# A change to a kernel

A Trainium2 kernel in Tile for eight cores. Each change is traced through the code before it is run; then its result is given, and at the end why.

## The inputs

From the reference program:

~~~python
kernel_name = 'mk_decoder_preln_d1_seqx_r4_8a57bb'
~~~

The reference program's inputs, by name, type and shape, before any split over the cores:

~~~text
x: bfloat16 [8, 100, 512]
ctx_2048: bfloat16 [8, 361, 512]
L0_attn_w_qkv: bfloat16 [1536, 512]
L0_attn_b_qkv: bfloat16 [1536]
L0_attn_w_out: bfloat16 [512, 512]
L0_attn_b_out: bfloat16 [512]
L0_xattn_Wq: bfloat16 [512, 512]
L0_xattn_bq: bfloat16 [512]
L0_xattn_Wk: bfloat16 [512, 512]
L0_xattn_bk: bfloat16 [512]
L0_xattn_Wv: bfloat16 [512, 512]
L0_xattn_bv: bfloat16 [512]
L0_xattn_Wo: bfloat16 [512, 512]
L0_xattn_bo: bfloat16 [512]
L0_ffn_gate_w: bfloat16 [8, 512]
L0_ffn_gate_b: bfloat16 [8]
L0_ffn_W1: bfloat16 [8, 256, 512]
L0_ffn_W2: bfloat16 [8, 512, 256]
L0_ffn_W3: bfloat16 [8, 256, 512]
L0_ffn_Ws1: bfloat16 [256, 512]
L0_ffn_Ws2: bfloat16 [512, 256]
L0_ffn_Ws3: bfloat16 [256, 512]
~~~

## The kernel

This version passes the check below.

~~~python
import math
import concourse.bass as bass
import concourse.tile as tile
from concourse import mybir
from concourse.kernels.custom_comms.operand import DstId, remote_transfer
from concourse.libnrt import (
    TRN2_NUM_CORES_PER_NODE,
    PhysicalAddress,
    get_dma_mask_from_physical,
    logical_to_physical_core_id,
)
BF = mybir.dt.bfloat16
F32 = mybir.dt.float32
ALU = mybir.AluOpType
ACT = mybir.ActivationFunctionType
AX = mybir.AxisListType
ET = mybir.EngineType
T = 100
C = 361
CP = 363
D = 512
E = 8
NEG = -1.0e30
EPS = 1e-5
LIMIT = 1.0e17
SC = 1.0 / math.sqrt(32.0)
KC = [(0, 121), (121, 120), (241, 120)]
BAT = ("core_a", "core_b", "hbm")
def input_shard_spec():
    return {"x": (BAT, None, None), "ctx_2048": (BAT, None, None)}
def gather_to_rank0(tc, everyA, everyB, mine):
    n = TRN2_NUM_CORES_PER_NODE
    def phys(lg, node4):
        return logical_to_physical_core_id(lg, node4, trn_type="TRN2")
    alike = all(phys(lg, 0) == phys(lg, 1) for lg in range(n))
    with tc.collective(replica_groups=[list(range(8))], shared_outs=[everyA[:], everyB[:]], sems=2) as cc:
        for arm in tc.SwitchCoreId([ET.Pool], n=n if alike else 4 * n):
            lg = arm.logical % n
            rank = lg % 8
            ids = [phys(lg - rank + r, arm.node_id_4) for r in range(8)]
            masks = [get_dma_mask_from_physical(p, ids[0]) for p in ids]
            pa = PhysicalAddress.from_phys(ids[0])
            cc.remote_dma_fused(
                [
                    remote_transfer(
                        dst_ids=[DstId(rid=pa.rid, pnc=pa.pnc)],
                        dma_engine_mask=masks[rank],
                        remote_sem=cc.sems[rank // 4].sem,
                        src=mine[:],
                        dst=(everyA, everyB)[rank // 4][:, rank % 4, :],
                    )
                ]
            )
            if rank == 0:
                for h, dst in enumerate((everyA, everyB)):
                    n_eng = sum(bin(m).count("1") for m in masks[4 * h : 4 * h + 4])
                    cc.wait_inc(cc.sems[h], n_eng, acquire=[dst[:]])
def kernel(tc, ins, outs):
    nc = tc.nc
    out = outs[0]
    ins = {k: (v[:] if len(v.shape) == 1 else v[:, :] if len(v.shape) == 2 else v[:, :, :]) for k, v in ins.items()}
    with (
        tc.sbuf_pool(name="w", bufs=1) as wp,
        tc.sbuf_pool(name="sb", bufs=1) as sb,
        tc.sbuf_pool(name="rot", bufs=2) as rot,
        tc.psum_pool(name="ps", bufs=1) as ps,
    ):
        ops = []
        def at(t, fn):
            ops.append((t, len(ops), fn))
        cnt = [0]
        def bk(shape, dt=F32):
            return pst("b", shape, dt, 6)
        def pst(tag, shape, dt=F32, bufs=1):
            cnt[0] += 1
            return ps.tile(shape, dt, name=f"{tag}{cnt[0]}", tag=tag, bufs=bufs)
        def mm(o, l, r, st, sp=False):
            nc.tensor.matmul(o, lhsT=l, rhs=r, start=st, stop=sp, skip_group_check=True)
        def rg(t, g):
            return t[32 * g : 32 * g + 32]
        def wtile(name, rows, cols):
            return wp.tile([128, cols // 128, rows], BF, name=name)
        P = {}
        with tc.manual_schedule(engines={ET.PE, ET.Activation, ET.DVE, ET.Pool, ET.SP}):
            x = sb.tile([T, D], BF, name="x")
            nc.sync.dma_start(out=x[:], in_=ins["x"][0])
            def wT(name, src, rows, cols, eng=nc.sync):
                t = wtile(name, rows, cols)
                eng.dma_start_transpose(out=t[:], in_=src)
                return t
            wk = wT("wk", ins["L0_attn_w_qkv"][512:1024, :], 512, 512)
            nc.scalar.preload_act_table_set("natural_log_exp_and_others")
            wq = wT("wq", ins["L0_attn_w_qkv"][0:512, :], 512, 512)
            ctx = sb.tile([121, 3, D], BF, name="ctx")
            wv = wT("wv", ins["L0_attn_w_qkv"][1024:1536, :], 512, 512)
            wo = wT("wo", ins["L0_attn_w_out"], 512, 512)
            xk = wT("xk", ins["L0_xattn_Wk"], 512, 512)
            xq = wT("xq", ins["L0_xattn_Wq"], 512, 512)
            xv = wT("xv", ins["L0_xattn_Wv"], 512, 512)
            xo = wT("xo", ins["L0_xattn_Wo"], 512, 512)
            ws1 = wT("ws1", ins["L0_ffn_Ws1"], 256, 512)
            ws3 = wT("ws3", ins["L0_ffn_Ws3"], 256, 512)
            ws2 = wT("ws2", ins["L0_ffn_Ws2"], 512, 256)
            w1, w3, w2, w2n = {}, {}, {}, {}
            order = [nc.alloc_registers(f"order{k}", engines=[ET.SP]) for k in range(E)]
            nsp = nc.alloc_registers("n_sp", engines=[ET.SP])
            def slot_load(k):
                e = bass.ds(P["order", k], 1)
                if k >= 3:
                    w2n[k] = wp.tile([128, 4, 256], BF, name=f"w2n_{k}")
                    nc.sync.dma_start(out=w2n[k][:], in_=ins["L0_ffn_W2"][e].rearrange("a (c p) i -> p (a c) i", p=128))
                w1[k] = wT(f"w1_{k}", ins["L0_ffn_W1"][e].rearrange("a i d -> (a i) d"), 256, 512)
                w3[k] = wT(f"w3_{k}", ins["L0_ffn_W3"][e].rearrange("a i d -> (a i) d"), 256, 512)
                if k < 3:
                    w2[k] = wT(f"w2_{k}", ins["L0_ffn_W2"][e].rearrange("a d i -> (a d) i"), 512, 256)
            ident = sb.tile([128, 128], BF, name="ident")
            nc.gpsimd.memset(ident[:], 1.0)
            nc.gpsimd.affine_select(
                out=ident[:], in_=ident[:], compare_op=ALU.is_equal, fill=0.0, base=0,
                pattern=[[-1, 128]], channel_multiplier=1,
            )
            ones = sb.tile([128, 128], BF, name="ones")
            nc.vector.memset(ones[:], 1.0)
            zeros = sb.tile([128, D], BF, name="zeros")
            nc.vector.memset(zeros[:], 0.0)
            B1 = sb.tile([128, D], BF, name="B1")
            nc.vector.memset(B1[:], 0.0)
            B = sb.tile([128, D], BF, name="B")
            nc.vector.memset(B[:], 0.0)
            gb = sb.tile([128, E], BF, name="gb")
            nc.gpsimd.dma_start(out=gb[:], in_=ins["L0_ffn_gate_b"].partition_broadcast(128))
            iop = sb.tile([128, 1], mybir.dt.int32, name="iop")
            nc.gpsimd.iota(iop[:], pattern=[[0, 1]], base=0, channel_multiplier=1)
            nc.gpsimd.dma_start(out=B1[0:3, :], in_=ins["L0_attn_b_qkv"].rearrange("(a n) -> a n", a=3))
            nc.gpsimd.dma_start(out=B1[3:4, :], in_=ins["L0_attn_b_out"].rearrange("(a n) -> a n", a=1))
            mkq = sb.tile([T, T], BF, name="mkq")
            nc.gpsimd.memset(mkq[:], 0.0)
            nc.gpsimd.affine_select(
                out=mkq[:], in_=mkq[:], compare_op=ALU.is_ge, fill=NEG, base=0,
                pattern=[[1, T]], channel_multiplier=-1,
            )
            ctxT = sb.tile([128, 4, CP], BF, name="ctxT")
            hot32 = sb.tile([128, T], BF, name="hot32")
            mine = sb.tile([128, D], BF, name="mine")
            everyA = sb.tile([128, 4, D], BF, name="everyA")
            everyB = sb.tile([128, 4, D], BF, name="everyB")
            gw = sb.tile([8, D], BF, name="gw")
            def ctxload(j):
                o, n = KC[j]
                nc.gpsimd.dma_start(out=ctx[0:n, j, :], in_=ins["ctx_2048"][0, o : o + n, :])
            def bload(row, nm):
                nc.gpsimd.dma_start(out=B[row : row + 1, :], in_=ins[nm].rearrange("(a n) -> a n", a=1))
            bload(5, "L0_xattn_bo")
            nc.gpsimd.memset(hot32[:], 0.0)
            nc.gpsimd.memset(hot32[32:33, :], 1.0)
            ctxload(0)
            bload(32, "L0_xattn_bq")
            nc.gpsimd.memset(mine[:], 0.0)
            ctxload(1)
            nc.gpsimd.memset(ctxT[:, :, 241:242], 0.0)
            nc.gpsimd.memset(ctxT[:, :, 362:363], 0.0)
            ctxload(2)
            nc.gpsimd.dma_start(out=gw[:], in_=ins["L0_ffn_gate_w"])
            bvB = sb.tile([121, D], BF, name="bvB")
            bm4 = sb.tile([128, 4], F32, name="bm4")
            nc.vector.tensor_reduce(
                out=bm4[:], in_=ident[:].rearrange("p (g c) -> p g c", g=4), axis=AX.X, op=ALU.add
            )
            bm = sb.tile([128, 4, T], BF, name="bm")
            nc.vector.tensor_copy(out=bm[:], in_=bm4[:].unsqueeze(2).to_broadcast([128, 4, T]))
            sel8 = sb.tile([128, 8, 128], BF, name="sel8")
            nc.vector.tensor_copy(out=sel8[:], in_=ident[:, 0:8].unsqueeze(2).to_broadcast([128, 8, 128]))
            gtop = sb.tile([128, E], F32, name="gtop")
            gidx = sb.tile([128, E], mybir.dt.uint32, name="gidx")
            gidf = sb.tile([128, E], F32, name="gidf")
            iopf = sb.tile([128, 1], F32, name="iopf")
            gcan = sb.tile([128, E], F32, name="gcan")
            gnf = sb.tile([128, 1], F32, name="gnf")
            gn = sb.tile([128, 1], mybir.dt.int32, name="gn")
            selE = sb.tile([128, E], BF, name="selE")
            def experts_order():
                nc.vector.max(out=gtop[:], in_=gb[:])
                nc.vector.tensor_scalar(
                    out=gcan[:], in0=gtop[:], scalar1=1.01, scalar2=gtop[:, 1:2], op0=ALU.add, op1=ALU.is_ge
                )
                nc.vector.tensor_reduce(out=gnf[:], in_=gcan[:], axis=AX.X, op=ALU.add)
                nc.vector.tensor_copy(out=gn[:], in_=gnf[:])
                nc.vector.max_index(out=gidx[:], in_max=gtop[:], in_values=gb[:])
            at(5.5, experts_order)
            def slot_sel():
                nc.gpsimd.tensor_copy(out=gidf[:], in_=gidx[:])
                nc.gpsimd.tensor_copy(out=iopf[:], in_=iop[:])
                nc.gpsimd.tensor_scalar(out=selE[:], in0=gidf[:], scalar1=iopf[:], scalar2=None, op0=ALU.is_equal)
            at(11.0, slot_sel)
            at(11.1, lambda: (nc.gpsimd.memset(everyA[:], 0.0), nc.gpsimd.memset(everyB[:], 0.0)))
            at(11.2, lambda: nc.gpsimd.dma_start(out=bvB[:], in_=ins["L0_xattn_bv"].partition_broadcast(121)))
            nreg = nc.alloc_registers("n", engines=[ET.PE, ET.Activation, ET.DVE, ET.Pool, ET.SP])
            by_eng = {r.engine: r for r in nreg}
            def n_load(eng):
                nc.reg_load(by_eng[eng], gn[0:1, 0:1])
            at(5.6, lambda: n_load(ET.Activation))
            at(21.99, lambda: n_load(ET.PE))
            at(15.35, lambda: n_load(ET.DVE))
            at(15.2, lambda: n_load(ET.Pool))
            def sp_regs():
                nc.reg_load([next(iter(r)) for r in order], gidx[0:1, 0:8])
                n_load(ET.SP)
                for k in range(E):
                    P["order", k] = nc.snap(order[k], engines=[ET.SP], donate=True, min_val=0, max_val=E - 1)
                slot_load(0)
                slot_load(1)
            at(10.0, sp_regs)
            st = sb.tile([T, 6], F32, name="st")
            mv = sb.tile([T, 2], F32, name="mv")
            l1 = sb.tile([T, 1], F32, name="l1")
            rs1 = sb.tile([T, 1], F32, name="rs1")
            xn = sb.tile([T, D], BF, name="xn")
            xT = sb.tile([128, 4, T], BF, name="xT")
            def f():
                nc.vector.bn_stats(out=st[:], in_=x[:])
                nc.vector.bn_aggr(out=mv[:], in_=st[:])
                nc.scalar.activation(l1[:], mv[:, 1:2], ACT.Ln, bias=EPS)
                nc.scalar.activation(rs1[:], l1[:], ACT.Exp, scale=-0.5)
                nc.vector.tensor_scalar(
                    out=xn[:], in0=x[:], scalar1=mv[:, 0:1], scalar2=rs1[:], op0=ALU.subtract, op1=ALU.mult
                )
                for hf in range(2):
                    pt = bk([128, 2, T], BF)
                    for k in range(2):
                        kk = 2 * hf + k
                        nc.tensor.transpose(pt[:, k, :], xn[:, 128 * kk : 128 * kk + 128], ident[0:T, 0:T])
                    if hf:
                        nc.scalar.copy(xT[:, 2:4], pt[:])
                    else:
                        nc.vector.tensor_copy(out=xT[:, 0:2], in_=pt[:])
            at(2.2, f)
            def warm(n, w=400):
                if "warm" not in P:
                    P["warm"] = pst("y", [128, D])
                for _ in range(n):
                    mm(P["warm"][:, 0:w], zeros[:, 0:128], zeros[:, 0:w], True, True)
            def warmb(n, w=400):
                p = bk([128, D])
                for _ in range(n):
                    mm(p[:, 0:w], zeros[:, 0:128], zeros[:, 0:w], True, True)
            at(21.85, lambda: warmb(2))
            at(21.95, lambda: warmb(1, 100))
            at(22.03, lambda: warmb(7))
            at(0.5, lambda: warm(7))
            at(2.15, lambda: warm(1))
            qz = sb.tile([128, 4, 4, T], BF, name="qz")
            kT = sb.tile([128, 4, T], BF, name="kT")
            pT = sb.tile([T, 4, 4, T], BF, name="pT")
            v = sb.tile([T, D], BF, name="v")
            def kproj():
                pk = bk([128, 4, T])
                for c in range(4):
                    for k in range(4):
                        mm(pk[:, c, :], wk[:, k, 128 * c : 128 * c + 128], xT[:, k, :], k == 0, k == 3)
                nc.scalar.copy(kT[:], pk[:])
            def qproj(c):
                pq = bk([128, T])
                for k in range(4):
                    mm(pq[:], wq[:, k, 128 * c : 128 * c + 128], xT[:, k, :], k == 0)
                mm(pq[:], B1[:, 128 * c : 128 * c + 128], sel8[:, 0, 0:T], False, True)
                masked(qz[:, c], pq, c == 1)
            def masked(dst, p, on_act):
                if on_act:
                    for g in range(4):
                        nc.scalar.activation(dst[:, g, :], p[:], ACT.Copy, scale=bm4[:, g : g + 1])
                else:
                    nc.vector.tensor_tensor(
                        out=dst, in0=p[:].unsqueeze(1).to_broadcast([128, 4, T]), in1=bm[:], op=ALU.mult
                    )
            def sview(c):
                return P["s", c][:]
            def smask(c):
                P["s", c] = bk([T, 4, T])
                mm(sview(c), ident[0:T, 0:T], mkq[:].unsqueeze(1).to_broadcast([T, 4, T]), True)
            def sself(c):
                mm(sview(c), kT[:, c, :], qz[:, c], False, True)
                nc.scalar.activation(pT[:, c], sview(c), ACT.Exp, scale=SC)
            def vproj(hf):
                cs = slice(256 * hf, 256 * hf + 256)
                p = bk([T, 256])
                for i in range(4):
                    mm(p[:], xT[:, i, :], wv[:, i, cs], i == 0)
                mm(p[:], sel8[:, 2, 0:T], B1[:, cs], False, True)
                if hf:
                    nc.vector.tensor_copy(out=v[:, cs], in_=p[:])
                else:
                    nc.scalar.copy(v[:, cs], p[:])
            at(2.0, lambda: smask(0))
            at(2.1, lambda: smask(1))
            at(4.8, kproj)
            at(5.70, lambda: qproj(0))
            at(5.80, lambda: qproj(1))
            at(5.90, lambda: qproj(2))
            at(6.00, lambda: sself(0))
            at(6.10, lambda: qproj(3))
            at(6.15, lambda: smask(2))
            at(6.20, lambda: sself(1))
            at(6.25, lambda: smask(3))
            at(6.40, lambda: sself(2))
            at(6.50, lambda: sself(3))
            at(6.60, lambda: vproj(0))
            at(6.70, lambda: vproj(1))
            def f():
                XT = P["XT"] = pst("xt", [128, 4, T])
                for o in range(4):
                    mm(XT[:, o, :], x[:, 128 * o : 128 * o + 128], ident[0:T, 0:T], o == 0)
            at(4.85, f)
            at(4.86, lambda: [mm(P["XT"][:, o, :], B1[:, 128 * o : 128 * o + 128], sel8[:, 3, 0:T], False) for o in range(4)])
            aT = sb.tile([128, 4, T], BF, name="aT")
            gx = sb.tile([128, 2, 5], F32, name="gx")
            def guard(i):
                nc.vector.tensor_reduce(
                    out=gx[:, 1, i : i + 1], in_=P["rg", i][:].rearrange("p a t -> p (a t)"), axis=AX.X, op=ALU.min
                )
            def recip(p, on_act, i):
                S = P["S", p]
                w = 1 if i > 2 else 2
                r = P["r", p] = P["rg", i] = rot.tile([128, w, T], F32, name=f"r{i}", bufs=1)
                if on_act:
                    lr = rot.tile([128, w, T], F32, name=f"lr{w}")
                    nc.scalar.activation(lr[:], S[:], ACT.Ln)
                    nc.scalar.activation(r[:], lr[:], ACT.Exp, scale=-1.0, accum_out=gx[:, 0, i : i + 1])
                else:
                    nc.vector.reciprocal(r[:], S[:])
            def nmul(p, dst):
                cs = slice(2 * p, 2 * p + 2) if dst is aT or p == 0 else slice(p + 1, p + 2)
                nc.vector.tensor_tensor(
                    out=dst[:, cs, :], in0=P["U", p][:], in1=P["r", p][:], op=ALU.mult
                )
            def sum1(c):
                if c % 2 == 0:
                    P["S", c // 2] = bk([128, 2, T])
                for g in range(4):
                    mm(rg(P["S", c // 2], g)[:, c % 2, :], ones[0:T, 0:32], pT[:, c, g, :], True, True)
            def pv1(c):
                if c % 2 == 0:
                    P["U", c // 2] = bk([128, 2, T])
                for g in range(4):
                    h = 4 * c + g
                    mm(rg(P["U", c // 2], g)[:, c % 2, :], v[:, 32 * h : 32 * h + 32], pT[:, c, g, :], True, True)
            def out1(c):
                for o in range(4):
                    mm(P["XT"][:, o, :], wo[:, c, 128 * o : 128 * o + 128], aT[:, c, :], False, c == 3)
            at(6.65, lambda: (sum1(0), sum1(1)))
            at(6.66, lambda: recip(0, True, 0))
            at(6.76, lambda: (sum1(2), sum1(3)))
            at(6.77, lambda: recip(1, True, 1))
            for c in range(4):
                at(10.0 + 0.1 * c, lambda c=c: pv1(c))
                if c % 2:
                    at(10.01 + 0.1 * c, lambda c=c: nmul(c // 2, aT))
                at(10.7 + 0.1 * c, lambda c=c: out1(c))
            k2 = sb.tile([128, 4, CP], BF, name="k2")
            v2 = sb.tile([121, 3, D], BF, name="v2")
            def ctxtr(j):
                o, n = KC[j]
                p = bk([128, 4, 122], BF)
                for k in range(4):
                    nc.tensor.transpose(p[:, k, 0:n], ctx[0:n, j, 128 * k : 128 * k + 128], ident[0:n, 0:n])
                if j < 3:
                    nc.vector.tensor_copy(out=ctxT[:, :, 121 * j : 121 * j + n], in_=p[:, :, 0:n])
                else:
                    nc.scalar.copy(ctxT[:, :, 121 * j : 121 * j + n], p[:, :, 0:n])
            for j in range(3):
                at((10.15, 10.85, 11.1)[j], lambda j=j: ctxtr(j))
            def k2proj(c):
                p = bk([128, CP])
                for k in range(4):
                    mm(p[:], xk[:, k, 128 * c : 128 * c + 128], ctxT[:, k, :], k == 0, k == 3)
                if c in (1, 2):
                    nc.scalar.copy(k2[:, c, :], p[:])
                else:
                    nc.vector.tensor_copy(out=k2[:, c, :], in_=p[:])
            at(11.75, lambda: k2proj(0))
            at(11.8, lambda: k2proj(1))
            at(11.85, lambda: k2proj(2))
            def v2proj(j, k):
                if k == 0:
                    P["v2", j] = bk([121, D]) if j == 1 else pst("y", [121, D])
                p = P["v2", j]
                mm(p[:], ctxT[:, k, 121 * j : 121 * j + 121], xv[:, k, :], k == 0, k == 3)
                if k == 3:
                    nc.vector.tensor_tensor(out=v2[:, j, :], in0=p[:], in1=bvB[:], op=ALU.add)
            xb = [sb.tile([128, 4, T], BF, name=f"xb{i}") for i in range(2)]
            xcT = [sb.tile([128, 4, T], BF, name=f"xcT{i}") for i in range(2)]
            sq = [sb.tile([128, 4, T], BF, name=f"sq{i}") for i in range(2)]
            ln = [sb.tile([128, T], F32, name=f"ln{i}") for i in range(2)]
            rstd = [sb.tile([128, T], F32, name=f"rstd{i}") for i in range(2)]
            mrep = [sb.tile([128, T], BF, name=f"mrep{i}") for i in range(2)]
            onesd = sb.tile([128, 128], BF, name="onesd")
            at(1.0, lambda: nc.gpsimd.memset(onesd[:], 1.0 / D))
            msq = [sb.tile([128, T], F32, name=f"msq{i}") for i in range(2)]
            var = [sb.tile([128, T], F32, name=f"var{i}") for i in range(2)]
            def lnA(i):
                XT = P["XT"]
                mp = P["mp"] = bk([128, T])
                for hf in range(2):
                    hs = slice(2 * hf, 2 * hf + 2)
                    nc.scalar.copy(xb[i][:, hs], XT[:, hs])
                    nc.vector.tensor_tensor(out=sq[i][:, hs], in0=xb[i][:, hs], in1=xb[i][:, hs], op=ALU.mult)
                    for o in (2 * hf, 2 * hf + 1):
                        mm(mp[:], onesd[:], xb[i][:, o, :], o == 0, o == 3)
                nc.scalar.copy(mrep[i][:], mp[:])
                nc.scalar.activation(msq[i][:], mp[:], ACT.Square)
            def lnB(i):
                ss = bk([128, T])
                for o in range(4):
                    mm(ss[:], onesd[:], sq[i][:, o, :], o == 0, o == 3)
                nc.vector.tensor_tensor(out=var[i][:], in0=ss[:], in1=msq[i][:], op=ALU.subtract)
                nc.vector.tensor_scalar(out=var[i][:], in0=var[i][:], scalar1=0.0, scalar2=None, op0=ALU.max)
                nc.scalar.activation(ln[i][:], var[i][:], ACT.Ln, bias=EPS)
                nc.scalar.activation(rstd[i][:], ln[i][:], ACT.Exp, scale=-0.5)
                nc.vector.tensor_tensor(
                    out=xcT[i][:], in0=xb[i][:], in1=mrep[i][:].unsqueeze(1).to_broadcast([128, 4, T]), op=ALU.subtract
                )
            q2 = sb.tile([128, 4, T], BF, name="q2")
            pT2 = sb.tile([121, 12, 4, T], BF, name="pT2")
            aT2 = sb.tile([128, 4, T], BF, name="aT2")
            at(11.5, lambda: lnA(0))
            def normalized(i, dst):
                lnB(i)
                for hf in range(2):
                    nc.vector.tensor_tensor(
                        out=dst[:, 2 * hf : 2 * hf + 2, :], in0=xcT[i][:, 2 * hf : 2 * hf + 2, :],
                        in1=rstd[i][:].unsqueeze(1).to_broadcast([128, 2, T]), op=ALU.mult,
                    )
            x1T = sb.tile([128, 4, T], BF, name="x1T")
            at(11.7, lambda: normalized(0, x1T))
            def q2proj(c):
                pq = bk([128, T])
                mm(pq[:], B[:, 128 * c : 128 * c + 128], hot32[:], True)
                for k in range(4):
                    mm(pq[:], xq[:, k, 128 * c : 128 * c + 128], x1T[:, k, :], False, k == 3)
                if c == 1:
                    nc.scalar.copy(q2[:, c, :], pq[:])
                else:
                    nc.vector.tensor_copy(out=q2[:, c, :], in_=pq[:])
            def scores(Q, h):
                gs = (2 * h, 2 * h + 1)
                s = [bk([121, 4, T]) for _ in gs]
                for i in range(4):
                    c, j = divmod(4 * Q + i, 3)
                    for g in gs:
                        mm(s[g % 2][:, i, :], rg(k2, g)[:, c, 121 * j : 121 * j + 121], rg(q2, g)[:, c, :], True, True)
                for g in gs:
                    nc.scalar.activation(pT2[:, 4 * Q : 4 * Q + 4, g, :], s[g % 2][:], ACT.Exp, scale=SC)
            def part(c):
                return (0, c) if c < 2 else (c - 1, 0)
            def pv2(c):
                p, q = part(c)
                if c != 1:
                    P["U", p] = bk([128, 2 if c == 0 else 1, T])
                for j, (_, n) in enumerate(KC):
                    for g in range(4):
                        h = 4 * c + g
                        mm(
                            rg(P["U", p], g)[:, q, :], v2[0:n, j, 32 * h : 32 * h + 32],
                            pT2[0:n, 3 * c + j, g, :], j == 0, j == 2,
                        )
            def sum2(c):
                p, q = part(c)
                if c != 1:
                    P["S", p] = bk([128, 2 if c == 0 else 1, T])
                for j, (_, n) in enumerate(KC):
                    for g in range(4):
                        mm(
                            rg(P["S", p], g)[:, q, :], ones[0:n, 0:32], pT2[0:n, 3 * c + j, g, :], j == 0, j == 2
                        )
            def out2(c):
                if c == 0:
                    for o in range(4):
                        mm(P["XT"][:, o, :], B[:, 128 * o : 128 * o + 128], sel8[:, 5, 0:T], False)
                for o in range(4):
                    mm(P["XT"][:, o, :], xo[:, c, 128 * o : 128 * o + 128], aT2[:, c, :], False, c == 3)
            V = [(lambda j=j, k=k: v2proj(j, k)) for j in range(3) for k in range(4)]
            S4 = [(lambda Q=Q, h=h: scores(Q, h)) for Q in range(3) for h in range(2)]
            seq = [
                *[(lambda c=c: q2proj(c)) for c in range(4)],
                S4[0], S4[1], lambda: k2proj(3), S4[2], V[0], V[1], S4[3], *V[2:6], S4[4], V[6], V[7], S4[5], *V[8:12],
                lambda: sum2(0), lambda: sum2(1), lambda: recip(0, True, 2), lambda: pv2(0), lambda: pv2(1),
                lambda: sum2(2), lambda: recip(1, True, 3), lambda: sum2(3), lambda: recip(2, True, 4),
                lambda: pv2(2), lambda: pv2(3),
                lambda: nmul(0, aT2), lambda: nmul(1, aT2), lambda: nmul(2, aT2), *[(lambda c=c: out2(c)) for c in range(4)],
            ]
            for i, fn in enumerate(seq):
                at(15.0 + 0.01 * i, fn)
            def yinit():
                for hf, tag in enumerate(("y", "xt")):
                    y = P["y", hf] = pst(tag, [T, 256])
                    for o in range(2):
                        mm(y[:, 128 * o : 128 * o + 128], xb[1][:, 2 * hf + o, :], ident[:], o == 0)
            at(22.01, yinit)
            x2T = sb.tile([128, 4, T], BF, name="x2T")
            at(21.9, lambda: lnA(1))
            at(22.0, lambda: normalized(1, x2T))
            gwT = sb.tile([128, 4, 8], BF, name="gwT")
            def f():
                pg = bk([128, 4, 8])
                for k in range(4):
                    mm(pg[:, k, :], gw[0:8, 128 * k : 128 * k + 128], selE[0:8, :], True, True)
                nc.scalar.copy(gwT[:], pg[:])
            at(11.55, f)
            gm = sb.tile([T, 1], F32, name="gm")
            ge = sb.tile([T, E], F32, name="ge")
            gs = sb.tile([T, 1], F32, name="gs")
            gr = sb.tile([T, 1], F32, name="gr")
            sc = sb.tile([T, E], F32, name="sc")
            bi = sb.tile([T, E], F32, name="bi")
            top = sb.tile([T, 8], F32, name="top")
            DWP = ((0, 2), (2, 2), (4, 4))
            dwR = {e0: sb.tile([T, ne, 128], BF, name=f"dwR{e0}") for e0, ne in DWP}
            dwB = sb.tile([128, E, T], BF, name="dwB")
            gok = sb.tile([128, 2, 5], BF, name="gok")
            gcnt = sb.tile([1, 1], mybir.dt.int32, name="gcnt")
            def gate(guards=False):
                pl = bk([128, 512])
                for k in range(4):
                    mm(pl[0:T, 0:E], x2T[:, k, :], gwT[:, k, :], k == 0, k == 3)
                nc.vector.tensor_reduce(out=gm[:], in_=pl[0:T, 0:E], axis=AX.X, op=ALU.max, negate=True)
                if guards:
                    guard(3)
                    guard(4)
                    nc.vector.tensor_scalar(out=gok[:, 0, :], in0=gx[:, 0], scalar1=LIMIT, scalar2=None, op0=ALU.is_lt)
                    nc.vector.tensor_scalar(
                        out=gok[:, 1, :], in0=gx[:, 1], scalar1=1.0 / LIMIT, scalar2=None, op0=ALU.is_gt
                    )
                nc.scalar.activation(ge[:], pl[0:T, 0:E], ACT.Exp, bias=gm[:], accum_out=gs[:])
                nc.scalar.preload_act_table_set("silu_and_others")
                nc.vector.reciprocal(gr[:], gs[:])
                nc.vector.scalar_tensor_tensor(
                    out=bi[:], in0=ge[:], scalar=gr[:], in1=gtop[0:T], op0=ALU.mult, op1=ALU.add
                )
                nc.vector.max(out=top[:], in_=bi[:])
                nc.vector.scalar_tensor_tensor(
                    out=sc[:], in0=bi[:], scalar=top[:, 1:2], in1=ge[:], op0=ALU.is_ge, op1=ALU.mult
                )
                for e0, ne in DWP:
                    (nc.gpsimd if e0 else nc.vector).tensor_scalar(
                        out=dwR[e0][:], in0=sc[:, e0 : e0 + ne].unsqueeze(2).to_broadcast([T, ne, 128]),
                        scalar1=gr[:], scalar2=1.0, op0=ALU.mult, op1=ALU.mult,
                    )
            at(23.0, lambda: gate(True))
            def guard_end():
                pc = bk([128, 512])
                for m in range(10):
                    mm(pc[0:1, 0:1], gok[:, m // 5, m % 5 : m % 5 + 1], ones[:, 0:1], m == 0, m == 9)
                nc.vector.tensor_copy(out=gcnt[:], in_=pc[0:1, 0:1])
            for i, t in enumerate((15.095, 15.145, 15.295)):
                at(t, lambda i=i: guard(i))
            at(23.62, guard_end)
            greg = nc.alloc_registers("guard", engines=[ET.PE, ET.Activation, ET.DVE, ET.Pool, ET.SP])
            g_eng = {r.engine: r for r in greg}
            def g_load(eng):
                nc.reg_load(g_eng[eng], gcnt[0:1, 0:1])
            at(24.95, lambda: g_load(ET.PE))
            at(24.95, lambda: g_load(ET.Activation))
            at(24.95, lambda: g_load(ET.DVE))
            at(24.95, lambda: g_load(ET.Pool))
            def gate2(e0, ne):
                pb = bk([128, ne, T])
                for e in range(ne):
                    mm(pb[:, e, :], dwR[e0][:, e, :], ident[0:T, 0:T], True, True)
                if e0:
                    nc.scalar.copy(dwB[:, e0 : e0 + ne, :], pb[:])
                else:
                    nc.vector.tensor_copy(out=dwB[:, e0 : e0 + ne, :], in_=pb[:])
            def wts(i):
                if i == 0:
                    return ws1, ws3, 0, ws2, 0
                return w1[i - 1], w3[i - 1], 0, w2[i - 1], 0
            def w2turn(k):
                w2[k] = wtile(f"w2_{k}", 512, 256)
                for q in range(2):
                    p = bk([128, 512], BF)
                    for c in range(4):
                        nc.tensor.transpose(p[:, 128 * c : 128 * c + 128], w2n[k][:, c, 128 * q : 128 * q + 128], ident[:])
                    if q:
                        nc.vector.tensor_copy(out=w2[k][:, q, :], in_=p[:])
                    else:
                        nc.scalar.copy(w2[k][:, q, :], p[:])
            def up(i):
                a1, a3, c0, _, _ = wts(i)
                hp = P["hp", i] = bk([128, 4, T])
                for q in range(4):
                    w = a1 if q < 2 else a3
                    for k in range(4):
                        mm(hp[:, q, :], w[:, k, c0 + 128 * (q % 2) : c0 + 128 * (q % 2) + 128], x2T[:, k, :], k == 0, k == 3)
            def silu(i):
                if ("sl", i) not in P:
                    sl = P["sl", i] = rot.tile([128, 2, T], BF, name="sl", bufs=9)
                    nc.scalar.activation(sl[:], P["hp", i][:, 0:2, :], ACT.Silu)
            def actf(i):
                hp = P["hp", i]
                silu(i)
                sl = P.pop(("sl", i))
                hT = P["hT", i] = rot.tile([128, 2, T], BF, name="hT", bufs=9)
                if i == 0:
                    nc.vector.tensor_tensor(out=hT[:], in0=sl[:], in1=hp[:, 2:4, :], op=ALU.mult)
                else:
                    t2 = rot.tile([128, 2, T], BF, name="t2", bufs=9)
                    nc.vector.tensor_tensor(
                        out=t2[:], in0=hp[:, 2:4, :], in1=dwB[:, i - 1, :].unsqueeze(1).to_broadcast([128, 2, T]),
                        op=ALU.mult,
                    )
                    nc.vector.tensor_tensor(out=hT[:], in0=sl[:], in1=t2[:], op=ALU.mult)
            def down(i):
                _, _, _, a2, d0 = wts(i)
                for hf in range(2):
                    for q in range(2):
                        mm(P["y", hf][:], P["hT", i][:, q, :], a2[:, q, d0 + 256 * hf : d0 + 256 * hf + 256], False)
            at(23.5, lambda: up(0))
            at(23.6, lambda: up(1))
            at(23.65, lambda: gate2(*DWP[0]))
            at(24.75, lambda: gate2(*DWP[1]))
            at(24.92, lambda: gate2(*DWP[2]))
            at(23.7, lambda: actf(0))
            at(23.71, lambda: silu(1))
            at(24.6, lambda: actf(1))
            at(24.7, lambda: up(2))
            at(24.8, lambda: down(0))
            at(24.9, lambda: actf(2))
            for _, _, fn in sorted(ops, key=lambda z: z[:2]):
                fn()
        n = nc.snap(nreg, donate=True, min_val=2, max_val=E)
        ENG = {ET.PE, ET.Activation, ET.DVE, ET.Pool, ET.SP}
        def more(k):
            if k == E:
                with tc.manual_schedule(engines=ENG):
                    down(k - 1)
                    down(k)
                return
            with tc.If(n > k, preferred_fallthrough_block=False) as cmp:
                with tc.manual_schedule(engines=ENG):
                    slot_load(k)
                    if k >= 3:
                        w2turn(k)
                    up(k + 1)
                    actf(k + 1)
                    down(k - 1)
                more(k + 1)
            with cmp.Else():
                with tc.manual_schedule(engines=ENG):
                    down(k - 1)
                    down(k)
        more(2)
        with tc.manual_schedule(engines=ENG):
            nc.vector.tensor_copy(out=mine[0:T, 0:256], in_=P["y", 0][:])
            nc.scalar.copy(mine[0:T, 256:512], P["y", 1][:])
            g_load(ET.SP)
            n_ok = nc.snap(greg, donate=True, min_val=0, max_val=1280)
        def exact():
            def layernorm_T(src, nme, dst):
                st = sb.tile([T, 6], F32, name=f"fst{nme}")
                mv = sb.tile([T, 2], F32, name=f"fmv{nme}")
                ln = sb.tile([T, 1], F32, name=f"fln{nme}")
                rs = sb.tile([T, 1], F32, name=f"frs{nme}")
                xn = sb.tile([T, D], BF, name=f"fxn{nme}")
                nc.vector.bn_stats(out=st[:], in_=src)
                nc.vector.bn_aggr(out=mv[:], in_=st[:])
                nc.scalar.activation(ln[:], mv[:, 1:2], ACT.Ln, bias=EPS)
                nc.scalar.activation(rs[:], ln[:], ACT.Exp, scale=-0.5)
                nc.vector.tensor_scalar(
                    out=xn[:], in0=src, scalar1=mv[:, 0:1], scalar2=rs[:], op0=ALU.subtract, op1=ALU.mult
                )
                p = bk([128, 4, T], BF)
                for k in range(4):
                    nc.tensor.transpose(p[:, k, :], xn[:, 128 * k : 128 * k + 128], ident[0:T, 0:T])
                nc.vector.tensor_copy(out=dst[:], in_=p[:])
            def projT(dst, w, src, bias=None, hot=None):
                p = bk([128, 4, T])
                for c in range(4):
                    for k in range(4):
                        mm(p[:, c, :], w[:, k, 128 * c : 128 * c + 128], src[:, k, :], k == 0, k == 3 and bias is None)
                    if bias is not None:
                        mm(p[:, c, :], bias[:, 128 * c : 128 * c + 128], hot, False, True)
                nc.vector.tensor_copy(out=dst[:], in_=p[:])
            def proj(w, src, hot, bias):
                p = bk([T, D])
                for k in range(4):
                    mm(p[:], src[:, k, :], w[:, k, :], k == 0)
                mm(p[:], hot, bias[:], False, True)
                return p
            def normalize(U, S, nme):
                r = sb.tile([128, 4, T], F32, name=f"fr{nme}")
                nc.vector.reciprocal(r[:], S[:])
                a = sb.tile([128, 4, T], BF, name=f"fa{nme}")
                nc.vector.tensor_tensor(out=a[:], in0=U[:], in1=r[:], op=ALU.mult)
                return a
            nc.scalar.preload_act_table_set("natural_log_exp_and_others")
            mqk = sb.tile([T, T], BF, name="fmqk")
            nc.gpsimd.memset(mqk[:], 0.0)
            nc.gpsimd.affine_select(
                out=mqk[:], in_=mqk[:], compare_op=ALU.is_ge, fill=NEG, base=0,
                pattern=[[-1, T]], channel_multiplier=1,
            )
            ind4 = sb.tile([128, 4], F32, name="find4")
            nc.vector.tensor_reduce(
                out=ind4[:], in_=ident[:].rearrange("p (g c) -> p c g", g=4)[:, 0:4, :], axis=AX.X, op=ALU.add
            )
            sel = sb.tile([128, 4, 128], BF, name="fsel")
            nc.vector.tensor_copy(out=sel[:], in_=ind4[:].unsqueeze(2).to_broadcast([128, 4, 128]))
            hot32 = sb.tile([128, T], BF, name="fhot")
            nc.gpsimd.memset(hot32[:], 0.0)
            nc.gpsimd.memset(hot32[32:33, :], 1.0)
            nm = sb.tile([T, 128], BF, name="fnm")
            nc.vector.memset(nm[:], 0.0)
            nm2 = sb.tile([T, 128], BF, name="fnm2")
            nc.vector.memset(nm2[:], 0.0)
            xT = sb.tile([128, 4, T], BF, name="fxT")
            layernorm_T(x[:], "1", xT)
            qT = sb.tile([128, 4, T], BF, name="fqT")
            kT = sb.tile([128, 4, T], BF, name="fkT")
            projT(qT, wq, xT, B1, sel8[:, 0, 0:T])
            projT(kT, wk, xT, B1, sel8[:, 1, 0:T])
            pv = proj(wv, xT, sel8[:, 2, 0:T], B1)
            v = sb.tile([T, D], BF, name="fv")
            nc.scalar.copy(v[:], pv[:])
            for g in range(4):
                s1 = bk([T, 4, T])
                mm(s1[:], ident[0:T, 0:T], mqk[:].unsqueeze(1).to_broadcast([T, 4, T]), True)
                for c in range(4):
                    mm(s1[:, c, :], rg(qT, g)[:, c, :], rg(kT, g)[:, c, :], False, True)
                nc.vector.tensor_reduce(
                    out=nm[:, 32 * g : 32 * g + 4], in_=s1[:], axis=AX.X, op=ALU.max, negate=True
                )
            pn = bk([128, T], BF)
            nc.tensor.transpose(pn[:], nm[:], ident[0:T, 0:T])
            nmT = sb.tile([128, T], BF, name="fnmT")
            nc.vector.tensor_copy(out=nmT[:], in_=pn[:])
            U = pst("xt", [128, 4, T])
            S = pst("y", [128, 4, T])
            for g in range(4):
                s2 = bk([T, 4, T])
                mm(s2[:], ident[0:T, 0:T], mkq[:].unsqueeze(1).to_broadcast([T, 4, T]), True)
                for c in range(4):
                    mm(s2[:, c, :], rg(kT, g)[:, c, :], rg(qT, g)[:, c, :], False)
                    mm(s2[:, c, :], rg(sel, g)[:, c, 0:T], rg(nmT, g), False, True)
                pg = rot.tile([T, 4, T], BF, name="fpT")
                nc.scalar.activation(pg[:], s2[:], ACT.Exp, scale=SC)
                for c in range(4):
                    h = 4 * c + g
                    mm(rg(U, g)[:, c, :], v[:, 32 * h : 32 * h + 32], pg[:, c, :], True, True)
                    mm(rg(S, g)[:, c, :], ones[0:T, 0:32], pg[:, c, :], True, True)
            po = proj(wo, normalize(U, S, "1"), sel8[:, 3, 0:T], B1)
            x1 = sb.tile([T, D], F32, name="fx1")
            nc.vector.tensor_tensor(out=x1[:], in0=po[:], in1=x[:], op=ALU.add)
            x1T = sb.tile([128, 4, T], BF, name="fx1T")
            layernorm_T(x1[:], "2", x1T)
            q2 = sb.tile([128, 4, T], BF, name="fq2")
            nc.vector.tensor_copy(out=k2[:, :, 241:242], in_=k2[:, :, 240:241])
            projT(q2, xq, x1T, B, hot32[:])
            U2 = pst("xt", [128, 4, T])
            S2 = pst("y", [128, 4, T])
            for c in range(4):
                for g in range(4):
                    s = bk([T, C + 1])
                    mm(s[:], rg(q2, g)[:, c, :], rg(k2, g)[:, c, 0 : C + 1], True, True)
                    nc.vector.tensor_reduce(
                        out=nm2[:, 32 * g + c : 32 * g + c + 1], in_=s[:], axis=AX.X, op=ALU.max, negate=True
                    )
                pn = bk([128, T], BF)
                nc.tensor.transpose(pn[:], nm2[:], ident[0:T, 0:T])
                nT = rot.tile([128, T], BF, name="fnT")
                nc.vector.tensor_copy(out=nT[:], in_=pn[:])
                for g in range(4):
                    h = 4 * c + g
                    for j, (o, n) in enumerate(KC):
                        s = bk([121, T])
                        mm(s[0:n], rg(k2, g)[:, c, 121 * j : 121 * j + n], rg(q2, g)[:, c, :], True)
                        mm(s[0:n], rg(sel, g)[:, c, 0:n], rg(nT, g), False, True)
                        pg = rot.tile([121, T], BF, name="fpT2", bufs=4)
                        nc.scalar.activation(pg[0:n], s[0:n], ACT.Exp, scale=SC)
                        mm(rg(U2, g)[:, c, :], v2[0:n, j, 32 * h : 32 * h + 32], pg[0:n], j == 0, j == 2)
                        mm(rg(S2, g)[:, c, :], ones[0:n, 0:32], pg[0:n], j == 0, j == 2)
            po = proj(xo, normalize(U2, S2, "2"), sel8[:, 5, 0:T], B)
            x2 = sb.tile([T, D], F32, name="fx2")
            nc.vector.tensor_tensor(out=x2[:], in0=po[:], in1=x1[:], op=ALU.add)
            layernorm_T(x2[:], "3", x2T)
            gate()
            for e0, ne in DWP:
                gate2(e0, ne)
            for hf, tag in enumerate(("y", "xt")):
                P["y", hf] = pst(tag, [T, 256])
                mm(P["y", hf][:], zeros[:, 0:T], zeros[:, 0:256], True)
            for i in range(9):
                if i > 2:
                    slot_load(i - 1)
                if i > 3:
                    w2turn(i - 1)
                up(i)
                actf(i)
                down(i)
            for hf in range(2):
                cs = slice(256 * hf, 256 * hf + 256)
                nc.vector.tensor_tensor(out=mine[0:T, cs], in0=P["y", hf][:], in1=x2[:, cs], op=ALU.add)
        with tc.If(n_ok != 1280, preferred_fallthrough_block=False):
            exact()
        nc.scalar.dma_start(out=out[0], in_=mine[0:T, :])
        gather_to_rank0(tc, everyA, everyB, mine)
        nc.sync.dma_start(out=out[1:4].rearrange("b s d -> s b d"), in_=everyA[0:T, 1:4, :])
        nc.scalar.dma_start(out=out[4:8].rearrange("b s d -> s b d"), in_=everyB[0:T, :, :])
~~~

## The check

Each version is built for the chip and then run in the instruction-level simulator with its race detector on. The run must end, and the outputs must be finite and agree with the reference within bounds. A version can fail by a data race, a semaphore race, a deadlock, NaN or inf, wrong values, a read of memory that it has not written, or a refusal by the build. The simulator fills memory that was never written with NaN and refuses most reads of bytes that still belong to an earlier tile. Tile gives a tile its slot at its first write; tiles of one tag take their slots in the order in which the code first writes them, while other ready work may be reordered; a deadlock over slots is found when the kernel is built.

## Change 1, to the kernel above

~~~diff
--- before.py
+++ after.py
@@ -367,18 +367,24 @@
                 else:
                     nc.scalar.copy(ctxT[:, :, 121 * j : 121 * j + n], p[:, :, 0:n])
             for j in range(3):
-                at((10.15, 10.85, 11.1)[j], lambda j=j: ctxtr(j))
-            def k2proj(c):
-                p = bk([128, CP])
-                for k in range(4):
+                at((5.95, 6.605, 6.761)[j], lambda j=j: ctxtr(j))
+            def k2proj(c, ks=range(4)):
+                if 0 in ks:
+                    P["k2", c] = bk([128, CP])
+                p = P["k2", c]
+                for k in ks:
                     mm(p[:], xk[:, k, 128 * c : 128 * c + 128], ctxT[:, k, :], k == 0, k == 3)
-                if c in (1, 2):
-                    nc.scalar.copy(k2[:, c, :], p[:])
-                else:
-                    nc.vector.tensor_copy(out=k2[:, c, :], in_=p[:])
-            at(11.75, lambda: k2proj(0))
+                if 3 in ks:
+                    if c < 3:
+                        nc.scalar.copy(k2[:, c, :], p[:])
+                    else:
+                        nc.vector.tensor_copy(out=k2[:, c, :], in_=p[:])
+            at(11.4, lambda: k2proj(0, (0, 1)))
+            at(11.65, lambda: k2proj(0, (3,)))
+            at(11.7, lambda: normalized(0, x1T))
             at(11.8, lambda: k2proj(1))
             at(11.85, lambda: k2proj(2))
+            at(11.86, lambda: k2proj(3, (0, 1)))
             def v2proj(j, k):
                 if k == 0:
                     P["v2", j] = bk([121, D]) if j == 1 else pst("y", [121, D])
@@ -389,7 +395,8 @@
             xb = [sb.tile([128, 4, T], BF, name=f"xb{i}") for i in range(2)]
             xcT = [sb.tile([128, 4, T], BF, name=f"xcT{i}") for i in range(2)]
             sq = [sb.tile([128, 4, T], BF, name=f"sq{i}") for i in range(2)]
-            ln = [sb.tile([128, T], F32, name=f"ln{i}") for i in range(2)]
+            mhalf = sb.tile([128, T], F32, name="mhalf")
+            at(1.0, lambda: nc.gpsimd.memset(mhalf[:], -0.5))
             rstd = [sb.tile([128, T], F32, name=f"rstd{i}") for i in range(2)]
             mrep = [sb.tile([128, T], BF, name=f"mrep{i}") for i in range(2)]
             onesd = sb.tile([128, 128], BF, name="onesd")
@@ -403,6 +410,8 @@
                     hs = slice(2 * hf, 2 * hf + 2)
                     nc.scalar.copy(xb[i][:, hs], XT[:, hs])
                     nc.vector.tensor_tensor(out=sq[i][:, hs], in0=xb[i][:, hs], in1=xb[i][:, hs], op=ALU.mult)
+                    if hf and i == 0:
+                        k2proj(0, (2,))
                     for o in (2 * hf, 2 * hf + 1):
                         mm(mp[:], onesd[:], xb[i][:, o, :], o == 0, o == 3)
                 nc.scalar.copy(mrep[i][:], mp[:])
@@ -411,10 +420,11 @@
                 ss = bk([128, T])
                 for o in range(4):
                     mm(ss[:], onesd[:], sq[i][:, o, :], o == 0, o == 3)
-                nc.vector.tensor_tensor(out=var[i][:], in0=ss[:], in1=msq[i][:], op=ALU.subtract)
-                nc.vector.tensor_scalar(out=var[i][:], in0=var[i][:], scalar1=0.0, scalar2=None, op0=ALU.max)
-                nc.scalar.activation(ln[i][:], var[i][:], ACT.Ln, bias=EPS)
-                nc.scalar.activation(rstd[i][:], ln[i][:], ACT.Exp, scale=-0.5)
+                nc.vector.scalar_tensor_tensor(
+                    out=var[i][:], in0=ss[:], scalar=EPS, in1=msq[i][:], op0=ALU.add, op1=ALU.subtract
+                )
+                nc.vector.tensor_scalar(out=var[i][:], in0=var[i][:], scalar1=EPS, scalar2=None, op0=ALU.max)
+                nc.gpsimd.tensor_tensor(out=rstd[i][:], in0=var[i][:], in1=mhalf[:], op=ALU.pow)
                 nc.vector.tensor_tensor(
                     out=xcT[i][:], in0=xb[i][:], in1=mrep[i][:].unsqueeze(1).to_broadcast([128, 4, T]), op=ALU.subtract
                 )
@@ -430,16 +440,16 @@
                         in1=rstd[i][:].unsqueeze(1).to_broadcast([128, 2, T]), op=ALU.mult,
                     )
             x1T = sb.tile([128, 4, T], BF, name="x1T")
-            at(11.7, lambda: normalized(0, x1T))
             def q2proj(c):
                 pq = bk([128, T])
-                mm(pq[:], B[:, 128 * c : 128 * c + 128], hot32[:], True)
                 for k in range(4):
-                    mm(pq[:], xq[:, k, 128 * c : 128 * c + 128], x1T[:, k, :], False, k == 3)
-                if c == 1:
-                    nc.scalar.copy(q2[:, c, :], pq[:])
+                    mm(pq[:], xq[:, k, 128 * c : 128 * c + 128], x1T[:, k, :], k == 0, k == 3)
+                if c % 2:
+                    nc.scalar.activation(q2[:, c, :], pq[:], ACT.Identity, bias=bqT[:, c : c + 1])
                 else:
-                    nc.vector.tensor_copy(out=q2[:, c, :], in_=pq[:])
+                    nc.vector.tensor_scalar(
+                        out=q2[:, c, :], in0=pq[:], scalar1=bqT[:, c : c + 1], scalar2=None, op0=ALU.add
+                    )
             def scores(Q, h):
                 gs = (2 * h, 2 * h + 1)
                 s = [bk([121, 4, T]) for _ in gs]
@@ -481,8 +491,9 @@
             S4 = [(lambda Q=Q, h=h: scores(Q, h)) for Q in range(3) for h in range(2)]
             seq = [
                 *[(lambda c=c: q2proj(c)) for c in range(4)],
-                S4[0], S4[1], lambda: k2proj(3), S4[2], V[0], V[1], S4[3], *V[2:6], S4[4], V[6], V[7], S4[5], *V[8:12],
-                lambda: sum2(0), lambda: sum2(1), lambda: recip(0, True, 2), lambda: pv2(0), lambda: pv2(1),
+                S4[0], S4[1], lambda: k2proj(3, (2, 3)), S4[2], V[0], V[1], S4[3], V[2], V[3], S4[4], *V[4:6],
+                lambda: sum2(0), lambda: sum2(1), S4[5], *V[6:12],
+                lambda: recip(0, True, 2), lambda: pv2(0), lambda: pv2(1),
                 lambda: sum2(2), lambda: recip(1, True, 3), lambda: sum2(3), lambda: recip(2, True, 4),
                 lambda: pv2(2), lambda: pv2(3),
                 lambda: nmul(0, aT2), lambda: nmul(1, aT2), lambda: nmul(2, aT2), *[(lambda c=c: out2(c)) for c in range(4)],
@@ -499,12 +510,15 @@
             at(21.9, lambda: lnA(1))
             at(22.0, lambda: normalized(1, x2T))
             gwT = sb.tile([128, 4, 8], BF, name="gwT")
+            bqT = sb.tile([128, 4], F32, name="bqT")
             def f():
-                pg = bk([128, 4, 8])
+                pg = bk([128, 4, 9])
                 for k in range(4):
-                    mm(pg[:, k, :], gw[0:8, 128 * k : 128 * k + 128], selE[0:8, :], True, True)
-                nc.scalar.copy(gwT[:], pg[:])
-            at(11.55, f)
+                    mm(pg[:, k, 0:8], gw[0:8, 128 * k : 128 * k + 128], selE[0:8, :], True, True)
+                    mm(pg[:, k, 8:9], B[:, 128 * k : 128 * k + 128], hot32[:, 0:1], True, True)
+                nc.scalar.copy(gwT[:], pg[:, :, 0:8])
+                nc.scalar.copy(bqT[:], pg[:, :, 8])
+            at(10.02, f)
             gm = sb.tile([T, 1], F32, name="gm")
             ge = sb.tile([T, E], F32, name="ge")
             gs = sb.tile([T, 1], F32, name="gs")
~~~

### Trace

1. The hunks in order.
- Hunk 1 moves `ctxtr(j)` to 5.95, 6.605 and 6.761 (tag "b", `ctxT`). It splits `k2proj` by k-chunk, with the tile kept in `P["k2", c]`, and re-times chunks 0 and 3. It also moves the `normalized(0, x1T)` registration.
- Hunk 2 drops the `ln` list and adds `mhalf` [128,100] F32, memset on Pool at 1.0.
- Hunk 3 puts `k2proj(0, (2,))` inside `lnA(0)`.
- Hunk 4 replaces Ln/Exp in `lnB` by a fused DVE operation, a max with EPS, and a Pool `pow`.
- Hunk 5 takes the bias matmul out of `q2proj` and adds `bqT[:, c : c + 1]` during evacuation.
- Hunk 6 reorders `seq`: `sum2(0)` and `sum2(1)` before `S4[5]`, and `k2proj(3, (2, 3))` in place of the whole.
- Hunk 7 adds `bqT` [128,4] F32, widens `pg` to [128,4,9], and moves this `f` from 11.55 to 10.02.

2. Hunk 1, transposes. Is `ctx` loaded and is `ident` ready at 5.95? `ctxload(0..2)` and the `ident` instructions are issued directly in the body, before the final loop `for _, _, fn in sorted(ops, key=lambda z: z[:2])`. The reads are therefore traced after the writes and carry dependencies. Columns: j=0 fills 0..120, j=1 fills 121..240, j=2 fills 242..361. Columns 241 and 362 come from the two Pool memsets, also issued in the body. All 363 columns are written before `k2proj` reads them.

3. Can the earlier transposes exhaust the six "b" slots? By 5.95 the long-lived tiles are `P["s", 0]` and `P["s", 1]`; the `pt`, `pk` and `pq` tiles are each evacuated by their own copies. `ctxtr(0)` takes one slot, released by its DVE copy. At 6.605 and 6.761 the long-lived tiles are the score tiles awaiting their Exp and at most S0 and S1. Nothing needed to release them is queued behind a transpose. No cycle appears.

4. `k2proj` in parts. For c=0 the calls are (0,1) at 11.4, (2,) within `lnA(0)` at 11.5, and (3,) at 11.65. The start flag falls on k=0 and the stop flag on k=3, in order. Could `mp`'s start flag clear this group's bits? The Trainium skill (PSUM) limits that clear to the one 2 KiB bank written, and `mp` is a separate padded-to-a-bank tile, so the partial sum survives.

5. For c=3, (0,1) runs at 11.86 and (2,3) after `S4[1]`. Between them come four `pq` tiles and four score tiles, eight allocations with one slot held. The original holds `P["s", 0]` across seven later "b" tiles (s1, two pt, pk, three pq) with six slots, so slots are not tied to strict rotation. Five slots rotate here, and each is freed by an ACT or DVE evacuation that does not wait on chunk 3. Its evacuation precedes `S4[4]`, whose indices 4Q+i = 9..11 first need c=3. This closes.

6. Hunks 2 to 4. Who writes `mhalf` before the pow? The memset at 1.0 does, and the pow is traced at 11.7. The pow's operands `var`, `mhalf` and `rstd` are all SBUF, so the rule that GpSimd cannot touch PSUM is met. In `scalar_tensor_tensor` only `ss` is in PSUM and `msq` is in SBUF: one PSUM tensor input. Algebra: (ss + EPS) − msq, floored at EPS, raised to −0.5, equals the old max(var, 0) + EPS form. The Trainium skill does not say whether this engine takes `pow`. The removed `ln` list has no remaining reader; `exact` has a local `ln` of its own.

7. Closure names. `normalized` and `x1T` are defined after the moved registration, but the lambda looks them up only when the final loop runs, by which time both exist. The one 11.7 registration remains.

8. Hunk 5. `ACT.Identity` with a per-partition bias is legal. The Trainium skill (ScalarE) lists identity and copy as filler present in every set, so no table issue follows. `bqT` must be written before 15.0; it is written by the moved `f`.

9. Hunk 6. `sum2(0)` and `sum2(1)` read `pT2` indices 3c+j = 0..5. Q=0 writes 0..3 and Q=1 writes 4..7, so `S4[0]` to `S4[3]` cover them for all four g, and these precede. `V[4:6]` opens v2 j=1 in a "b" slot, then S0 takes one, `S4[5]` takes two, and `V[6:12]` closes j=1. At most four are live. `recip(0, True, 2)` follows. This closes.

10. Hunk 7. The new matmul `mm(pg[:, k, 8:9], B[:, 128 * k : 128 * k + 128], hot32[:, 0:1], True, True)` picks row 32 of `B`, which `bload(32, "L0_xattn_bq")` and the `hot32` memsets write in the body. Each `pg` region is a single matmul, so the start flags lose no accumulation. `pg` uses 4·9·4 = 144 bytes. The bias half is sound.

11. The other half at 10.02 is `mm(pg[:, k, 0:8], gw[0:8, 128 * k : 128 * k + 128], selE[0:8, :], True, True)`. Who has written `selE` by then? `gw` is loaded in the body. `selE = sb.tile([128, E], BF, name="selE")` carries no memset. Its sole writer is the line in `slot_sel`, `nc.gpsimd.tensor_scalar(out=selE[:], in0=gidf[:], scalar1=iopf[:], ...)`, registered by `at(11.0, slot_sel)`, a line the diff leaves alone.

12. Does tracing order really put the read first? The sort key is (t, index), and 10.02 < 11.0. The emitted sequence is `sp_regs` and `pv1(0)` at 10.0, then `f`, then later attention work, and only then `slot_sel`. In the old version 11.55 came after 11.0. Could dependency tracking rescue it? Dependencies follow traced accesses: a read traced before the write gives a write-after-read edge, so `slot_sel` is held until the matmuls have read. The four matmuls, k=0 to 3, therefore read `selE[0:8, :]` before any byte exists, on every schedule.

13. Consequence if the read were let through: NaN would enter `pg[:, k, 0:8]`, then `gwT`, then the gate logits. The unwritten read itself comes earlier than any NaN in an output.

14. Weighing. Slots, accumulation groups, `pT2` coverage and operand legality give no fault, apart from the unsettled `pow` support. The certain fault is the move of `f` to 10.02, ahead of `selE`'s only writer at 11.0. The forecast is a failure by reading never-written memory, met first at the k=0 gate-weight matmul; a NaN report is the nearest alternative.

Verdict before the run: it reads memory that it has not written, or goes out of bounds (chance of passing: 3 in 100).

### Result

The version read memory that it had not written, or went out of bounds.

~~~text
concourse.bass_interp.WorkerFailure: Worker process crashed during simulation: 1 (exit code 1), 2 (exit code 1), 3 (exit code 1), 4 (exit code 1), 5 (exit code 1), 6 (exit code 1), 7 (exit code 1), 8 (exit code 1)
Worker 1 raised RuntimeError: Attempt to read data for sbuf tensor selE_187 (id: 44) accessed memory that's uninitialized
(The other workers' errors are in this exception's `raised`, and on stderr.)
~~~

## Trying a fix

Steps 11 and 12 already found this fault: `selE_187` in the message is the tile `selE`, read by `f` at 10.02 before `slot_sel` writes it at 11.0. The repair must trace `slot_sel` first; 10.01 keeps the early `gwT` and `bqT`.

~~~diff
--- before.py
+++ after.py
@@ -192,5 +192,5 @@
                 nc.gpsimd.tensor_copy(out=iopf[:], in_=iop[:])
                 nc.gpsimd.tensor_scalar(out=selE[:], in0=gidf[:], scalar1=iopf[:], scalar2=None, op0=ALU.is_equal)
-            at(11.0, slot_sel)
+            at(10.01, slot_sel)
             at(11.1, lambda: (nc.gpsimd.memset(everyA[:], 0.0), nc.gpsimd.memset(everyB[:], 0.0)))
             at(11.2, lambda: nc.gpsimd.dma_start(out=bvB[:], in_=ins["L0_xattn_bv"].partition_broadcast(121)))
~~~

`slot_sel` needs `gidx`, written by `experts_order` at 5.5, and `iop`, written in the body, so all its inputs precede 10.01. On Pool it passes no other registered instruction, and `f` then waits for a real write of `selE`. No tile or slot is added. The remaining risk is a fault that the crash hid, chiefly the Pool `pow`, the split `k2proj` groups, or the new bounds of the outputs. Chance of passing: 85 in 100.

The patched version passed the check.

The pass confirms that tracing `slot_sel` before `f` gives `selE` its values before the matmuls read them, in the simulator; the patched version was not run on a chip. The patch cures the fault, adds no order beyond that need, and keeps every part of the change. The matmuls of `f`, and TensorE work behind them, now wait for `slot_sel` on Pool. Registering `f` just after 11.0 would also mend it, but give up the early key.

## Why change 1 failed

The rule that decides the case comes from the code: `sorted(ops, key=lambda z: z[:2])` fixes the trace order, and a dependency makes a read wait only for writes traced before it. A writer traced later is held behind the read instead. Before the change, 11.55 came after 11.0 and protected the read.

A chip would be harmed (not run): nothing makes the matmuls wait for the selection matrix, so they take whatever SBUF holds. `gwT`, and with it the gate logits, would be built from those bytes.

The trace in hindsight. The forecast of the trace was right, and steps 11 and 12 decided it. Step 5's counts (seven tiles after `P["s", 0]`, eight between the two `k2proj(3, ...)` parts) hold, as do step 10's 144 bytes. Step 9's four live tiles count only those that it names: the two score tiles of `S4[4]` may still wait for their Exp, which makes six, the number of "b" slots. Step 6 left Pool `pow` open. The patched version keeps that line, so build and simulator accept it; the chip remains unsettled. The same pass settles the slot questions of steps 3, 5 and 9 for a build. The run showed no second fault.

To carry over. When a change moves a block earlier in a time-keyed operation list, list every tile it reads and compare its new key with the key of each tile's writer, including writers the diff leaves alone.
